# Rebalancing the last attention units: which engine sums the softmax weights, the order of score maxima on the tensor engine, warm-up matmuls, and the waits of the normalisation and of a weight split

A Trainium2 kernel in raw Bass, reviewed for correctness before it was run.

## The reference

~~~python
import numpy as np
import jax
import jax.numpy as jnp
def _softmax(x, axis=-1):
    return jax.nn.softmax(x, axis=axis)
def _gelu(x):
    return jax.nn.gelu(x, approximate=True)
def _silu(x):
    return jax.nn.silu(x)
def _sigmoid(x):
    return jax.nn.sigmoid(x)
def _layernorm(x, axis=-1, eps=1e-05):
    m = jnp.mean(x, axis=axis, keepdims=True)
    v = jnp.var(x, axis=axis, keepdims=True)
    return (x - m) / jnp.sqrt(v + eps)
def _scatter_add(tgt, idx, src, axis=0):
    return tgt.at[idx].add(src)
def _segment_sum(src, seg, n):
    return jax.ops.segment_sum(src, seg, n)
kernel_name = 'mk_sandwich_d1_jaxref_r4_e679bc'
def setup_inputs(seed: int=0):
    np.random.seed(seed)
    _w = jnp.asarray
    def _L0_attn_setup():
        import jax, jax.numpy as jnp
        import numpy as np
        HIDDEN = 512
        N_HEADS = 16
        HEAD_DIM = HIDDEN // N_HEADS
        BATCH = 2
        SEQ = 512
        key = jax.random.key(seed)
        ks = jax.random.split(key, 9)
        std = HIDDEN ** (-0.5)
        inp = {'hidden_states': jax.random.normal(ks[0], (BATCH, SEQ, HIDDEN), dtype=jnp.float32), 'q_w': jax.random.normal(ks[1], (HIDDEN, HIDDEN), dtype=jnp.float32) * std, 'k_w': jax.random.normal(ks[2], (HIDDEN, HIDDEN), dtype=jnp.float32) * std, 'v_w': jax.random.normal(ks[3], (HIDDEN, HIDDEN), dtype=jnp.float32) * std, 'o_w': jax.random.normal(ks[4], (HIDDEN, HIDDEN), dtype=jnp.float32) * std, 'q_b': jnp.zeros((HIDDEN,), dtype=jnp.float32), 'k_b': jnp.zeros((HIDDEN,), dtype=jnp.float32), 'v_b': jnp.zeros((HIDDEN,), dtype=jnp.float32), 'o_b': jnp.zeros((HIDDEN,), dtype=jnp.float32)}
        return inp
    _L0_attn_in = _L0_attn_setup()
    def _L0_ffn_setup():
        import jax, jax.numpy as jnp
        import numpy as np
        HIDDEN = 512
        INTER = 2048
        BATCH, LOCAL_SEQ = (2, 1024)
        key = jax.random.key(seed)
        k1, k2, k3 = jax.random.split(key, 3)
        h_shard = jax.random.normal(k1, (BATCH, LOCAL_SEQ, HIDDEN), dtype=jnp.float32)
        w_gate_up = jax.random.normal(k2, (2 * INTER, HIDDEN), dtype=jnp.float32) * 0.02
        w_down = jax.random.normal(k3, (HIDDEN, INTER), dtype=jnp.float32) * 0.02
        return {'h_shard': h_shard, 'w_gate_up': w_gate_up, 'w_down': w_down}
    _L0_ffn_in = _L0_ffn_setup()
    _d = {'L0_attn_hidden_states': _L0_attn_in['hidden_states'], 'L0_attn_q_w': _L0_attn_in['q_w'], 'L0_attn_k_w': _L0_attn_in['k_w'], 'L0_attn_v_w': _L0_attn_in['v_w'], 'L0_attn_o_w': _L0_attn_in['o_w'], 'L0_attn_q_b': _L0_attn_in['q_b'], 'L0_attn_k_b': _L0_attn_in['k_b'], 'L0_attn_v_b': _L0_attn_in['v_b'], 'L0_attn_o_b': _L0_attn_in['o_b'], 'L0_ffn_w_gate_up': _L0_ffn_in['w_gate_up'], 'L0_ffn_w_down': _L0_ffn_in['w_down']}
    _x0 = _d['L0_attn_hidden_states']
    _d['L0_attn_hidden_states'] = jax.random.normal(jax.random.fold_in(jax.random.key(seed), 1), (2, 1024, 512), dtype=_x0.dtype)
    del _x0
    return _d
def reference(L0_attn_hidden_states, L0_attn_q_w, L0_attn_k_w, L0_attn_v_w, L0_attn_o_w, L0_attn_q_b, L0_attn_k_b, L0_attn_v_b, L0_attn_o_b, L0_ffn_w_gate_up, L0_ffn_w_down):
    def _L0_attn_ref(hidden_states, q_w, k_w, v_w, o_w, q_b, k_b, v_b, o_b):
        import jax, jax.numpy as jnp
        import numpy as np
        HIDDEN = 512
        N_HEADS = 16
        HEAD_DIM = HIDDEN // N_HEADS
        BATCH = 2
        SEQ = 512
        b, s, _ = hidden_states.shape
        def proj(w, bias):
            y = hidden_states @ w.T + bias
            return y.reshape(b, s, N_HEADS, HEAD_DIM).transpose(0, 2, 1, 3)
        q = proj(q_w, q_b)
        k = proj(k_w, k_b)
        v = proj(v_w, v_b)
        scale = 1.0 / jnp.sqrt(jnp.float32(HEAD_DIM))
        scores = jnp.einsum('bhqd,bhkd->bhqk', q, k) * scale
        qi = jnp.arange(s)[:, None]
        ki = jnp.arange(s)[None, :]
        scores = jnp.where(ki > qi, -jnp.inf, scores)
        attn = jax.nn.softmax(scores.astype(jnp.float32), axis=-1).astype(q.dtype)
        out = jnp.einsum('bhqk,bhkd->bhqd', attn, v)
        out = out.transpose(0, 2, 1, 3).reshape(b, s, HIDDEN)
        return out @ o_w.T + o_b
    def _L0_ffn_ref(h_shard, w_gate_up, w_down):
        import jax, jax.numpy as jnp
        import numpy as np
        HIDDEN = 512
        INTER = 2048
        BATCH, LOCAL_SEQ = (2, 1024)
        batch, local_seq, hidden = h_shard.shape
        gate_up = jnp.einsum('bsh,oh->bso', h_shard, w_gate_up)
        gate, up = jnp.split(gate_up, 2, axis=-1)
        h = jax.nn.silu(gate) * up
        out = jnp.einsum('bsi,hi->bsh', h, w_down)
        return out
    x = L0_attn_hidden_states
    x = x + _layernorm(_L0_attn_ref(_layernorm(x, axis=-1), L0_attn_q_w, L0_attn_k_w, L0_attn_v_w, L0_attn_o_w, L0_attn_q_b, L0_attn_k_b, L0_attn_v_b, L0_attn_o_b), axis=-1)
    x = x + _layernorm(_L0_ffn_ref(_layernorm(x, axis=-1), L0_ffn_w_gate_up, L0_ffn_w_down), axis=-1)
    return x
_drawn_inputs = setup_inputs
def setup_inputs(seed=0):
    import zlib
    import numpy as np
    out = dict(_drawn_inputs(seed))
    spreads = {'L0_attn_q_b': (0.0, 0.1),
     'L0_attn_k_b': (0.0, 0.1),
     'L0_attn_v_b': (0.0, 0.1),
     'L0_attn_o_b': (0.0, 0.1)}
    factors = {}
    for name, (base, spread) in spreads.items():
        noise = np.random.default_rng([zlib.crc32(name.encode()), seed]).standard_normal(out[name].shape)
        drawn = base * np.exp(spread * noise) if base else spread * noise
        out[name] = jnp.asarray(drawn.astype(out[name].dtype))
    for name, factor in factors.items():
        out[name] = (out[name] * factor).astype(out[name].dtype)
    return out
~~~

## The kernel before

This version passed the check below.

Parts that the change does not touch are left out, as marked.

~~~python
import concourse.bass as bass
from concourse import mybir
from contextlib import ExitStack
import numpy as np
F32 = mybir.dt.float32
F32R = mybir.dt.float32r
BF16 = mybir.dt.bfloat16
ALU = mybir.AluOpType
ACT = mybir.ActivationFunctionType
P = 128
BATCH, SEQ, HID = 2, 1024, 512
HEADS, HD = 16, 32
INTER = 2048
KT = HID // P
TT = SEQ // P
CH = 512
NCH = SEQ // CH
UNITS = HEADS // 2
QK_ROWS = 3 * HD
ROWS = QK_ROWS + 2
SCALE = float(1.0 / np.sqrt(np.float32(HD)))
MASKED = -1.0e30
EPS = 1e-5
RING = 4
X_SLOTS = 5
DMA = 16
CHUNKS = INTER // P
BLK = 512
BLOCKS = BATCH * SEQ // BLK
BT = BLK // P
GU = 2 * P
SETS = 2
BUSY = 2 * P
BUSY_AT_TILE = {1: 7, 2: 7, 3: 7, TT + 15: 3}
HALF = P * TT // SETS
SET = ((0, 3, 4, 7), (1, 2, 5, 6))
FOUR = (slice(0, 4, 3), slice(1, 3))
ROUNDS = [
# ... lines 39 to 48 left out
NR = len(ROUNDS)
assert all(sum(n for _, _, n in pieces) * P == CH for pieces in ROUNDS)
assert sum(n for pieces in ROUNDS for _, _, n in pieces) == TT * (TT + 1) // 2
DIAGONALS = [sum(kt == t for kt, t, _ in pieces) for pieces in ROUNDS]
FIRST = (0, 3)
LAST_OF_Q0, LAST_OF_K0 = 2, 6
EARLY_VALUES, LATE_VALUES = (0, 1, 3, 2, 4), (5, 6, 7, 8)
RINGED = [r for r in range(NR) if r not in FIRST]
P_SLOTS = 4
ADDED_AFTER = {0: 1, 1: 3, 3: 4, 4: 4, 2: 5, 5: 6, 6: 7, 7: 8, 8: 10}
NADD = 10
MAXES = [(0, 2, 1), (0, 3, 1), (1, 3, 1), (1, 2, 1), (1, 1, 1), (0, 0, 1), (0, 1, 1), (1, 0, 1),
         (1, 4, 2), (0, 5, 2), (1, 5, 2), (1, 6, 2), (0, 4, 2), (0, 6, 2), (0, 7, 2), (1, 7, 2)]
assert sorted(m[:2] for m in MAXES) == [(h, t) for h in range(2) for t in range(TT)]
MAX_OFF = [sum(m[2] for m in MAXES[:n]) for n in range(len(MAXES))]
BANKS_MAX = sum(m[2] for m in MAXES)
BANKS_OF_LAST = MAXES[-1][2]
NEEDS_REST = TT
EARLY = 6
SPLIT_K = 2
STACK_DMAS = 6
ALL_UNITS = BATCH * UNITS
HI_OF_PARTS = (0, 4, 6)
LAG_X = 3
START = [("X", 0), ("X", 1), ("X", 2), ("X", 3), ("V", 0), ("X", 4), ("X", 5), ("P", (0, 0)), ("X", 6), ("X", 7), ("V", 1), ("P", (0, 1)),
# ... lines 74 to 76 left out
AFTER_MAXIMA, AFTER_ROWS = 6, 7
WIDE_VALUES = (5, AFTER_MAXIMA, AFTER_ROWS)
# ... lines 79 to 84 left out
START_AT = {item: sum(banks_of(*before) for before in START[:n]) for n, item in enumerate(START)}
START_USES = sum(banks_of(*item) for item in START)
assert all(START_AT[item] % RING + banks_of(*item) <= RING for item in START if item[0] == "M")
REST_TILES = {1: (0, 1), 2: (2, 3), 3: (4, 5), 4: (6, 7)}
REST_AFTER = 12
SUM_BANKS = 2
V_STEPS = (-1, -1, -1, 2, 4, 6, 8, 9)
LAG_T = (3, 3)
EARLY_CHUNKS, PARKED = 4, 2
STD = 5
PAIR1 = CHUNKS + STD
ALL_GU = PAIR1 + CHUNKS
B_SEQ = [("D", 13), ("D", 14), ("D", 15), ("D", 5), ("G", 0), ("D", 6), ("D", 7), ("G", 1), ("D", 0), ("D", 8), ("G", 2), ("D", 1), ("D", 9),
         ("G", 3), ("D", 2), ("D", 10), ("G", 4), ("D", 3), ("D", 11), ("D", 12), ("W", 0), ("D", 4)]
B_DOWNS = [c for kind, c in B_SEQ if kind == "D"]
assert sorted(B_DOWNS) == list(range(CHUNKS))
PAIR_RING = ((4, 6, 5, 7), (0, 2, 1, 3))
OUT_BANKS = ((0, 1, 2, 3), PAIR_RING[0], (4, 5, 6, 7), PAIR_RING[1])
S1, S2, S3, S4 = range(4)
T1, T3, T2, T4 = range(4)
T_STEPS = 8
T_MADE = {T1: 3, T3: 5, T2: 6, T4: 8}
T_HI_AFTER = {("D", 1): (0,), ("D", 9): (1,), ("D", 2): (2,), ("D", 10): (3,)}
T_REST_AFTER = {("D", 1): (0,), ("D", 9): (1,), ("D", 2): (2,), ("D", 10): (3,)}
T_STEPS_AFTER = {("D", 5): (0,), ("D", 6): (1, 2), ("D", 7): (3,), ("D", 8): (4, 5, 6, 7)}
PER_PAIR, SUMS = 7, 7
B_SLOTS = 4
WHOLE = ((0, 0, KT), (1, 0, KT))
AFTER_TILE = {("O", 0): (0, ((1, KT // 2, KT),)), ("O", 3): (1, WHOLE), ("O", 7): (2, ((0, 0, KT // 2),)), ("T", 4): (2, ((0, KT // 2, KT), (1, 0, KT))), ("T", 5): (3, ((0, 0, KT),)), ("T", 6): (3, ((1, 0, KT // 2),)),
              ("T", 7): (3, ((1, KT // 2, KT),))}
MID = [("V", t) for t, _s in enumerate(V_STEPS) if _s < 0]
END = []
# ... lines 117 to 124 left out
BEFORE_SUMS = 2
BETWEEN = {("V", 2): (0,), ("T", 4): (1, 2), ("V", 6): (3,)}
def has_sums(g):
    return g >= 0 and g % UNITS > 0
def row_uses(g):
    if g == UNITS:
        return 0
    return NCH + (banks_of("V", AFTER_ROWS) if g == 0 else 0)
def use_body(g):
    use = START_USES
    for before in range(g):
        use += row_uses(before) + (BANKS_MAX if before + 1 < ALL_UNITS else 0) + SUM_BANKS * has_sums(before) + len(REST_TILES.get(before, ()))
        if before % UNITS == UNITS - 1:
            use += NCH + SUM_BANKS + len(MID)
    return use
def maxima_ahead_of_sums(g):
    return 2 if g + 2 == ALL_UNITS else EARLY
def summed_by_pe(g):
    return {ALL_UNITS - 3: (7, 8), ALL_UNITS - 2: (7, 8), ALL_UNITS - 1: (7, 8)}.get(g, ())
def adds_ahead_of_pe(g):
    return NADD * g + (7 if summed_by_pe(g) else NADD)
def use_of_max(g, n):
    if g == 0:
        return START_AT["M", n]
    rest = len(REST_TILES.get(g - 1, ())) if n >= REST_AFTER else 0
    return use_body(g - 1) + row_uses(g - 1) + MAX_OFF[n] + (SUM_BANKS * has_sums(g - 1) if n >= maxima_ahead_of_sums(g - 1) else 0) + rest
def use_of_rest(g, t):
    return use_of_max(g + 1, REST_AFTER) - len(REST_TILES[g]) + REST_TILES[g].index(t)
def use_of_rows(g):
    return USE_MID - NCH if g == UNITS else use_body(g)
def use_of_sums(g):
    if g % UNITS < UNITS - 1:
        return use_body(g + 1) + NCH + (MAX_OFF[maxima_ahead_of_sums(g + 1)] if g + 2 < ALL_UNITS else 0)
    if g + 1 < ALL_UNITS:
        return USE_MID + BEFORE_SUMS
    return use_body(g) + NCH + SUM_BANKS
USE_MID = use_body(UNITS) - SUM_BANKS - len(MID)
USE_END = use_of_sums(ALL_UNITS - 1) + 2
USES = USE_END + len(END)
assert use_body(0) % 2 == 0
def late_of(g, c):
    return 1 if g == 1 else 2 + NCH * (g - 2) + c
def use_of_p(g, c):
    return START_AT["P", (g, c)]
def use_of_xt(e):
    return START_AT["X", e]
def use_of(kind, b, t):
    if kind == "V" and b == 0:
        return START_USES + NCH if t == AFTER_ROWS else START_AT["V", t]
    if kind == "V" or b == 0:
        n = MID.index((kind, t))
# ... lines 176 to 186 left out
def added(g, r):
    return NADD * g + ADDED_AFTER[r]
NORMS = TT + 2 * BATCH * TT
ROOTS = TT + 1 + BATCH * (TT + 1)
# ... lines 191 to 206 left out
def build(nc, x, qk_w, v_w, o_w, v_b, o_b, gu_w, dn_w, x1_dram, out):
    ctx = ExitStack()
    with ctx:
        def sb(stack, name, shape, dt=F32):
            return stack.enter_context(nc.sbuf_tensor(name, shape, dt))
        def sem(name):
            return ctx.enter_context(nc.semaphore(name))
# ... lines 214 to 222 left out
        with att:
            q_stack = sb(att, "q_stack", [P, 2, 2, SEQ], F32R)
            k_stack = sb(att, "k_stack", [P, 2, 2, SEQ], F32R)
            st_hi = sb(att, "st_hi", [P, NCH, CH], F32R)
            st_lo = sb(att, "st_lo", [P, NCH, CH], F32R)
            qk_raw = sb(att, "qk_raw", [P, KT * P])
            qk_hi = sb(att, "qk_hi", [P, 2, KT, P], F32R)
# ... lines 230 to 304 left out
        ps = ctx.enter_context(nc.psum_tensor("ps", [P, 8, CH], F32))
        ps_cols = ps.rearrange("p b c -> p (b c)")
        ST_BANK, ACC_BANK, LATE_BANK = RING, RING + 2, RING + 3
# ... lines 308 to 311 left out
        G_BANK, U_BANK = 4, 6
# ... lines 313 to 324 left out
        T_WHOLE = {0: (T1, 0, 0), 1: (T3, 0, 1), 3: (T2, 1, 1), 6: (T4, 1, 0)}
        T_LESS = {2: (T1, T3, T1, 2), 4: (T3, T2, T3, 4), 5: (T2, T2, T1, 5), 7: (T4, T4, T2, 7)}
# ... lines 327 to 411 left out
        def _(sp):
# ... lines 413 to 467 left out
            def residual(b, extra):
                sp.wait_ge(p_used, 2 * UNITS * (b + 1))
                sp.wait_ge(p_added, NADD * UNITS * (b + 1))
                if b + 1 < BATCH:
                    sp.wait_ge(m_loaded, DMA * (UNITS + 1))
# ... lines 473 to 589 left out
        def _(pool):
# ... lines 591 to 618 left out
            def add_up(g):
                def slot(r):
                    return p_ring[ring_slot(g, r)]
                pool.wait_ge(p_ready, scored(g, 0, 1))
                if g:
                    pool.wait_ge(bank_full, use_of_sums(g - 1) + SUM_BANKS)
                nc.gpsimd.tensor_copy(p_sum[:, :, 0:P], firsts[:, 0, :, 0:P]).then_inc(p_added, 1)
                pool.wait_ge(p_ready, scored(g, 1, 1))
                nc.gpsimd.tensor_tensor(p_sum[:, :, P:CH], firsts[:, 0, :, P:CH], slot(1)[:, :, 0:3 * P], ALU.add).then_inc(p_added, 1)
                pool.wait_ge(p_added, NADD * g + 2)
                nc.gpsimd.tensor_tensor(p_sum[:, :, 3 * P:CH], p_sum[:, :, 3 * P:CH], slot(1)[:, :, 3 * P:CH], ALU.add).then_inc(p_added, 1)
                if UNITS <= g < ALL_UNITS - 2:
                    of_tokens(g - UNITS)
                pool.wait_ge(p_ready, scored(g, 4, 1))
                nc.gpsimd.tensor_tensor(p_sum[:, :, CH:SEQ], firsts[:, 1], slot(4), ALU.add).then_inc(p_added, 1)
                pool.wait_ge(p_added, NADD * g + 4)
                ends = p_sum.rearrange("p h (a n) -> p h a n", n=CH)[:, :, :, 2 * P:CH]
                nc.gpsimd.tensor_tensor(ends, ends, slot(2).rearrange("p h (a n) -> p h a n", n=2 * P), ALU.add).then_inc(p_added, 1)
                for r in (5, 6) if summed_by_pe(g) else (5, 6, 7):
                    pool.wait_ge(p_ready, scored(g, r, 1))
                    pool.wait_ge(p_added, NADD * g + r)
                    nc.gpsimd.tensor_tensor(p_sum[:, :, CH:SEQ], p_sum[:, :, CH:SEQ], slot(r), ALU.add).then_inc(p_added, 1)
                if summed_by_pe(g):
                    return
                pool.wait_ge(p_ready, scored(g, 8, 1))
                pool.wait_ge(p_added, NADD * g + 8)
                nc.gpsimd.tensor_tensor(p_sum[:, :, 5 * P:SEQ], p_sum[:, :, 5 * P:SEQ], slot(8)[:, :, 0:3 * P], ALU.add).then_inc(p_added, 1)
                pool.wait_ge(p_added, NADD * g + 9)
                nc.gpsimd.tensor_tensor(p_sum[:, :, 7 * P:SEQ], p_sum[:, :, 7 * P:SEQ], slot(8)[:, :, 3 * P:CH], ALU.add).then_inc(p_added, 1)
            def split_attn(b, k):
                pool.wait_ge(bank_free, use_of_sums(b * UNITS + 2 * k + 1) + 2)
                split(xt_hi[:, b, k, :], xt_lo[:, b, k, :], attn[:, k, :], attn_split)
            def gu_rest(n):
                s = n % 2
# ... lines 653 to 700 left out
                if n == 0:
                    qk_rest(1)
                    pool.wait_ge(rest_summed, TT)
                    nc.gpsimd.tensor_scalar(rest_less[:, :], rest_sum[:, :], -1.0 / HID, None, ALU.mult).then_inc(rest_centre, 1)
                    qk_rest(2)
            for b in range(BATCH):
                for u in range(UNITS):
                    g = b * UNITS + u
                    if b + 1 < BATCH and u >= UNITS - 2:
                        k = u - (UNITS - 2)
                        pool.wait_ge(attn_part_hi, k + 1)
                        nc.gpsimd.tensor_tensor(xt_lo[:, b, k, :], attn[:, k, :], xt_hi[:, b, k, :].bitcast(F32), ALU.subtract).then_inc(attn_split, 1)
                    if g + 1 == ALL_UNITS:
                        pool.wait_ge(bank_full, use_of_sums(g - 1) + SUM_BANKS)
                        gu_rest(0)
                        pool.wait_ge(p_added, NADD * ALL_UNITS)
                        gu_rest(1)
                        of_tokens(T_STEPS - 2)
                    if g + 3 < ALL_UNITS:
                        qk_rest(g + 3)
                    if g + 1 < ALL_UNITS:
                        add_up(g)
                if b + 1 < BATCH:
                    split_attn(b, KT - 2)
                for t in range(TT):
                    e = b * TT + t
                    n = TT + e
                    pool.wait_ge(x_loaded[n % X_SLOTS], DMA * (n // X_SLOTS + 1))
                    pool.wait_ge(y_ready, e + 1)
                    if e >= 2:
                        pool.wait_ge(x1_stored[e % 2], DMA * (e // 2))
# ... lines 732 to 808 left out
        def _(act):
# ... lines 810 to 812 left out
            def hi_of_xt(b, t, use):
                act.wait_ge(bank_full, use + 1)
                nc.scalar.activation(xt_hi[:, b, :, t * P:(t + 1) * P], ps[:, use % RING].rearrange("p (k c) -> p k c", k=KT),
                                     ACT.Copy).then_inc(xt_hi_ready, 1)
            def hi_of_proj(g, c, use=None):
# ... lines 818 to 864 left out
            def exps(g, r):
                if r in FIRST:
                    if g:
                        act.wait_ge(p_used, used(g - 1, r))
                        act.wait_ge(p_added, added(g - 1, r + 1))
                    to = firsts[:, FIRST.index(r)]
                else:
                    before = ring_before(g, r)
                    if before is not None:
                        act.wait_ge(p_used, used(*before))
                        act.wait_ge(p_added, added(*before))
                    to = p_ring[ring_slot(g, r)]
                for h in range(2):
                    act.wait_ge(score_full, scored(g, r, h))
                    nc.scalar.activation(to[:, h], ps[:, score_bank(g, r, h)], ACT.Exp, scale=SCALE).then_inc(p_ready, 1)
            def copy_acc(g):
                act.wait_ge(p_used, 2 * (g + 1))
                if g:
                    act.wait_ge(bank_free, use_of_sums(g - 1) + SUM_BANKS)
                nc.scalar.activation(outs[:, :], ps[:, ACC_BANK], ACT.Copy).then_inc(acc_read, 1)
            def hi_of_attn(b, c):
                g = (b + 1) * UNITS - 1
# ... lines 887 to 1156 left out
        def _(vec):
# ... lines 1158 to 1178 left out
            def lo_of_xt(b, t, use):
                tiles_lo[0] += 1
                vec.wait_ge(xt_hi_ready, tiles_lo[0])
                cols = slice(t * P, (t + 1) * P)
                nc.vector.tensor_tensor(xt_lo[:, b, :, cols], ps[:, use % RING].rearrange("p (k c) -> p k c", k=KT),
                                        xt_hi[:, b, :, cols].bitcast(F32), ALU.subtract).then_inc(bank_free, 1)
            def lo_of_proj(g, c, use=None):
                vec.wait_ge(st_hi_ready, NCH * g + c + 1)
                bank, free = (LATE_BANK, late_free) if use is None else (use % RING, bank_free)
                nc.vector.scalar_tensor_tensor(st_lo[:, c, :], ps[:, bank], qk_bias[:, g % UNITS:g % UNITS + 1], st_hi[:, c, :].bitcast(F32),
                                               ALU.add, ALU.subtract).then_inc(free, 1)
            def values(b, t):
                use = use_of("V", b, t)
                vec.wait_ge(bank_full, use + 1)
                if b and t == 0:
                    vec.wait_ge(p_used, 2 * UNITS * b)
                nc.vector.tensor_tensor(v[:, t, :], ps[:, use % RING], v_bias[:, :], ALU.add).then_inc(bank_free, 1 if b else banks_of("V", t))
            def maxima(g, tiles):
                for n in tiles:
                    h, t, banks = MAXES[n]
                    first = use_of_max(g, n)
                    vec.wait_ge(bank_full, first + banks)
                    scores = ps_cols[:, first % RING * CH:first % RING * CH + (t + 1) * P]
                    nc.vector.tensor_tensor_reduce(out=scores, in0=scores, in1=mask_q[:, SEQ - (t + 1) * P:], scale=1.0, scalar=MASKED,
                                                   op0=ALU.add, op1=ALU.max, accum_out=m_full[:, t, h:h + 1]).then_inc(bank_free, banks)
            def negated(g):
                use = use_of_rows(g)
                vec.wait_ge(bank_free, use if g else use_of_max(0, len(MAXES) - 1) + BANKS_OF_LAST)
                negative = ps[:, use % RING, 0:2 * TT].rearrange("p (h t) -> p h t", h=2)
                m_hi, m_lo = (m_cols[:, n * 2 * TT:(n + 1) * 2 * TT].rearrange("p (h t) -> p h t", h=2) for n in range(2))
                m = m_full.rearrange("p t h -> p h t")
                nc.vector.tensor_scalar(negative.bitcast(F32R), m, -1.0, None, ALU.mult).then_inc(dve_unit, 1)
                vec.wait_ge(dve_unit, g + 1)
                nc.vector.tensor_copy(m_hi, negative).then_inc(m_ready, 1)
                nc.vector.scalar_tensor_tensor(m_lo, m, -1.0, negative, ALU.mult, ALU.subtract).then_inc(m_ready, 1)
            def max_rows(g):
                use = use_of_rows(g)
                vec.wait_ge(bank_full, use + NCH)
                if g:
                    vec.wait_ge(m_loaded, DMA * g)
                nc.vector.tensor_copy(m_rows, ps[0:2 * 2 * TT, use % RING, 0:P]).then_inc(m_copied, 1)
                vec.wait_ge(m_copied, g + 1)
                vec.sem_inc(bank_free, NCH)
            def normalise(g, c):
                use, w = use_of_sums(g), HALF // NCH
                cols = slice(c * w, (c + 1) * w) if c is not None else slice(0, HALF)
                fours = slice(c, c + 1) if c is not None else slice(0, NCH)
                vec.wait_ge(bank_full, use + SUM_BANKS)
                sums = ps[:, use % RING, cols]
                columns = ps[:, (use + 1) % RING, cols]
                vec.wait_ge(bank_free, use)
                blocks = w // HD if c is not None else HALF // HD
                step(nc.vector.transpose(columns, sums))
                step(nc.vector.reciprocal(inverse[:, 0:blocks], columns.rearrange("p (b r) -> p b r", r=HD)[:, :, 0]))
                step(nc.vector.transpose(sums, inverse[:, 0:blocks].unsqueeze(2).broadcast_to([P, blocks, HD])))
                to = attn[(g % 2) * 2 * HD:(g % 2 + 1) * 2 * HD, g % UNITS // 2].rearrange("p (a f n) -> p a f n", f=4, n=P)
                vec.wait_ge(acc_read, g + 1)
                for half in range(SETS):
                    part = slice(half * 2 * HD, (half + 1) * 2 * HD)
                    done = nc.vector.tensor_tensor(to[:, fours, FOUR[half]], outs[part, cols].rearrange("p (a f n) -> p a f n", f=2, n=P),
                                                   ps[part, use % RING, cols].rearrange("p (a f n) -> p a f n", f=2, n=P), ALU.mult)
                if c == 0:
                    done.then_inc(half_normalised, 1)
                else:
                    done.then_inc(bank_free, SUM_BANKS)
            def add_up(g):
                def slot(r):
                    return p_ring[ring_slot(g, r)]
                vec.wait_ge(p_ready, scored(g, 0, 1))
                nc.vector.tensor_copy(p_sum[:, :, 0:P], firsts[:, 0, :, 0:P]).then_inc(p_added, 1)
                vec.wait_ge(p_ready, scored(g, 1, 1))
                nc.vector.tensor_tensor(p_sum[:, :, P:CH], firsts[:, 0, :, P:CH], slot(1)[:, :, 0:3 * P], ALU.add).then_inc(p_added, 1)
                vec.wait_ge(p_added, NADD * g + 2)
                nc.vector.tensor_tensor(p_sum[:, :, 3 * P:CH], p_sum[:, :, 3 * P:CH], slot(1)[:, :, 3 * P:CH], ALU.add).then_inc(p_added, 1)
                vec.wait_ge(p_ready, scored(g, 4, 1))
                nc.vector.tensor_tensor(p_sum[:, :, CH:SEQ], firsts[:, 1], slot(4), ALU.add).then_inc(p_added, 1)
                vec.wait_ge(p_added, NADD * g + 4)
                ends = p_sum.rearrange("p h (a n) -> p h a n", n=CH)[:, :, :, 2 * P:CH]
                nc.vector.tensor_tensor(ends, ends, slot(2).rearrange("p h (a n) -> p h a n", n=2 * P), ALU.add).then_inc(p_added, 1)
                for r in (5, 6):
                    vec.wait_ge(p_ready, scored(g, r, 1))
                    vec.wait_ge(p_added, NADD * g + r)
                    nc.vector.tensor_tensor(p_sum[:, :, CH:SEQ], p_sum[:, :, CH:SEQ], slot(r), ALU.add).then_inc(p_added, 1)
            def lo_of_attn(b, c):
                vec.wait_ge(attn_hi_ready, NCH * b + c + 1)
                cols = slice(c * CH, (c + 1) * CH)
                nc.vector.tensor_tensor(xt_lo[:, b, KT - 1, cols], attn[:, KT - 1, cols], xt_hi[:, b, KT - 1, cols].bitcast(F32),
                                        ALU.subtract).then_inc(attn_last_split, 1)
            def lo_of_part(b, k):
                vec.wait_ge(attn_part_hi, (KT - 1) * b + k)
                nc.vector.tensor_tensor(xt_lo[:, b, k, :], attn[:, k, :], xt_hi[:, b, k, :].bitcast(F32), ALU.subtract).then_inc(attn_split, 1)
            def body(g):
# ... lines 1271 to 1277 left out
                if g == 0:
                    scales_of_rest()
                    values(0, AFTER_ROWS)
                if not ahead:
                    for k in range(KT - 2):
                        lo_of_part(BATCH - 1, k)
                if ahead:
                    maxima(g + 1, range(maxima_ahead_of_sums(g)))
                if projected and g != UNITS:
                    lo_of_proj(g + 2, 0)
                if not ahead:
                    normalise(g - 1, None)
                    add_up(g)
# ... lines 1291 to 1295 left out
                if projected:
                    lo_of_proj(g + 2, 1)
                for t in REST_TILES.get(g, ()):
                    lo_of_xt(1, t, use_of_rest(g, t))
                if ahead:
# ... lines 1301 to 1316 left out
            def residual(b):
# ... lines 1318 to 1320 left out
                for t in range(TT + lag):
                    e, e1 = b * TT + t, b * TT + t - 1
                    first, second = t < TT, 1 <= t <= TT
                    if first:
                        use = use_of("O", b, t)
                        vec.wait_ge(bank_full, use + 1)
                        if t == 0:
                            vec.wait_ge(o_bias_loaded, DMA * (b + 1))
                        nc.vector.tensor_tensor(y[:, e % 2, :], ps[:, use % RING], o_bias, ALU.add).then_inc(bank_free, 1)
                    if b + 1 == BATCH and t == TT + 2:
                        hidden(0)
# ... lines 1332 to 1532 left out
        def _(pe):
            def three(dst, hi, lo, r_hi, r_lo, start, stop):
                nc.tensor.matmul(dst, hi, r_hi, start=start, stop=False)
                nc.tensor.matmul(dst, hi, r_lo, start=False, stop=False)
                return nc.tensor.matmul(dst, lo, r_hi, start=False, stop=stop)
            def keep_busy(bank, turns):
                for _ in range(turns):
                    nc.tensor.matmul(ps[:, bank, 0:BUSY], ident_bf[:, :], mask_q[:, 0:BUSY], start=True, stop=True)
            def ring(use):
                if use >= RING:
                    pe.wait_ge(bank_free, use - RING + 1)
                return ps[:, use % RING]
            def transpose_x(n, use):
# ... lines 1546 to 1581 left out
            def first_pass(g, n):
# ... lines 1583 to 1589 left out
                for half in range(banks):
                    bank = ps[:, (use + half) % RING]
                    width = min(CH, (t + 1) * P - half * CH)
                    last = nc.tensor.matmul(bank[:, 0:width], q_stack[0:QK_ROWS, s, h, t * P:(t + 1) * P],
                                            k_stack[0:QK_ROWS, s, h, half * CH:half * CH + width], start=True, stop=True)
                last.then_inc(bank_full, banks)
            def transpose_maxima(g):
                pe.wait_ge(m_ready, 2 * (g + 1))
                use = use_of_rows(g)
                ring(use + NCH - 1)
                nc.tensor.matmul(ps[0:2 * 2 * TT, use % RING, 0:P], m_cols[:, :], ident_r[:, :], start=True, stop=True).then_inc(bank_full, NCH)
            def scores(g, r):
                s = g % 2
                if r == 0:
                    pe.wait_ge(m_loaded, DMA * (g + 1))
                for h in range(2):
# ... lines 1606 to 1612 left out
                    for kt, t, n in ROUNDS[r]:
                        if kt == t:
                            diagonals.append(at_col)
                        last = nc.tensor.matmul(bank[:, at_col:at_col + n * P], k_stack[0:ROWS, s, h, kt * P:(kt + 1) * P],
                                                q_stack[0:ROWS, s, h, t * P:(t + n) * P], start=at_col == 0, stop=not DIAGONALS[r])
                        at_col += n * P
                    if len(diagonals) == 1:
# ... lines 1620 to 1625 left out
            def by_round(g, r, bank, left, start, stop):
                p = firsts[:, FIRST.index(r)] if r in FIRST else p_ring[ring_slot(g, r)]
                at_tile = 0
                for kt, t, n in ROUNDS[r]:
                    for half in range(SETS):
                        mine = [q for q in range(t, t + n) if q in SET[half]]
                        if not mine:
                            continue
                        j, jn = SET[half].index(mine[0]), len(mine)
# ... lines 1635 to 1642 left out
            def values(g, rounds):
                u = g % UNITS
                if rounds[0] == 0:
                    if u == 0:
                        pe.wait_ge(bank_free, use_of("V", g // UNITS, TT - 1) + 1)
                    if g:
                        pe.wait_ge(acc_read, g)
                pe.wait_ge(p_ready, scored(g, max(rounds), 1))
                for r in rounds:
# ... lines 1652 to 1654 left out
            def sums_of_round(g, r, start=False, stop=False):
                pe.wait_ge(p_ready, scored(g, r, 1))
                return by_round(g, r, use_of_sums(g) % RING, lambda kt, h: ones[:, :], start, stop)
            def sums_of_added(g, fours, start, stop):
                pe.wait_ge(p_added, adds_ahead_of_pe(g))
                cols = slice(fours.start * 2 * P, fours.stop * 2 * P)
                for half in range(SETS):
                    for h in range(2):
                        rows = slice((half * 2 + h) * HD, (half * 2 + h + 1) * HD)
                        moving = p_sum[:, h].rearrange("p (a f n) -> p a f n", f=4, n=P)[:, fours, FOUR[half]]
                        last = nc.tensor.matmul(ps[rows, use_of_sums(g) % RING, cols], ones[:, :], moving, start=start, stop=stop)
                return last
            def total(g):
                ring(use_of_sums(g))
                rounds = summed_by_pe(g)
                if rounds:
                    sums_of_added(g, slice(1, 2), True, False)
                    for r in rounds:
                        last = sums_of_round(g, r)
                    last.then_inc(p_added, NADD * (g + 1) - adds_ahead_of_pe(g))
                sums_of_added(g, slice(0, 1 if rounds else 2), not rounds, True).then_inc(bank_full, SUM_BANKS)
            def body(g):
                ahead, projected = g + 1 < ALL_UNITS, g + 2 < ALL_UNITS
                def maxima_of_next(*tiles):
                    for n in tiles if ahead else ():
                        first_pass(g + 1, n)
                def project_next(c, *ks):
                    if projected:
                        project(g + 2, c, ks)
                if g and g != UNITS:
                    project_next(0, 0, 1, 2)
                if projected and g != UNITS:
                    transpose_maxima(g)
                if g == 0:
                    values_of(AFTER_ROWS)
                if not ahead:
                    transpose_maxima(g)
                if has_sums(g):
                    values(g - 1, LATE_VALUES)
                if not projected:
                    pe.wait_ge(late_free, late_of(ALL_UNITS - 1, 1))
                if not ahead:
                    keep_busy(LATE_BANK, 3)
                    total(g - 1)
                elif not projected:
                    keep_busy(LATE_BANK, 4)
                    transpose_maxima(g)
                    keep_busy(LATE_BANK, 4)
                    maxima_of_next(0, 1)
                    total(g - 1)
                    keep_busy(LATE_BANK, 4)
                if g == UNITS:
                    scores(g, 0)
                    maxima_of_next(0, 1, 2)
                    scores(g, 1)
                    project_next(1, 0)
                    maxima_of_next(3)
                    scores(g, 2)
                    project_next(1, 1)
                    maxima_of_next(4, 5, 6)
                elif projected:
                    maxima_of_next(0)
                    project_next(0, 3)
                    maxima_of_next(1, 2)
                    scores(g, 0)
                    maxima_of_next(3, 4, 5)
                    scores(g, 1)
                else:
                    scores(g, 0)
                    maxima_of_next(2, 3)
                    scores(g, 1)
                    maxima_of_next(4, 5)
                if has_sums(g) and projected:
                    if g == 1:
                        pe.wait_ge(vo_split, 2 * KT)
                    total(g - 1)
                if not projected and ahead:
                    scores(g, 2)
                    maxima_of_next(6)
                    values(g, (0,))
                    scores(g, 3)
                    maxima_of_next(7)
                    values(g, (1,))
                    maxima_of_next(8)
                    scores(g, 4)
                    maxima_of_next(9)
                    values(g, (3,))
                    maxima_of_next(10)
                    scores(g, 5)
                    values(g, (2,))
                    maxima_of_next(11)
                    values(g, (4,))
                    maxima_of_next(12)
                    scores(g, 6)
                    maxima_of_next(13)
                    scores(g, 7)
                    maxima_of_next(14, 15)
                    scores(g, 8)
                    return
                if not ahead:
                    scores(g, 2)
                    scores(g, 3)
                    values(g, (0, 1))
                    scores(g, 4)
                    scores(g, 5)
                    values(g, (3, 2, 4))
                    scores(g, 6)
                    scores(g, 7)
                    values(g, (5, 6))
                    scores(g, 8)
                    ring(use_of_sums(g))
                    sums_of_added(g, slice(1, 2), True, False)
                    sums_of_added(g, slice(0, 1), False, False)
                    sums_of_round(g, 7).then_inc(p_added, NADD * (g + 1) - adds_ahead_of_pe(g))
                    values(g, (7,))
                    sums_of_round(g, 8, stop=True).then_inc(bank_full, SUM_BANKS)
                    values(g, (8,))
                    return
                if g != UNITS:
                    maxima_of_next(6)
                    scores(g, 2)
                    project_next(1, 0, 1)
                maxima_of_next(7)
                scores(g, 3)
                project_next(1, 2)
                maxima_of_next(8)
                scores(g, 4)
                maxima_of_next(9)
                project_next(1, 3)
                maxima_of_next(10)
                scores(g, 5)
                maxima_of_next(11)
                values(g, EARLY_VALUES[:3])
                for t in REST_TILES.get(g, ()):
                    transpose_rest(t, use_of_rest(g, t))
                values(g, EARLY_VALUES[3:])
                scores(g, 6)
                maxima_of_next(12, 13)
                scores(g, 7)
                maxima_of_next(14)
                scores(g, 8)
                maxima_of_next(15)
            def values_of(t):
                pe.wait_ge(bank_free, use_of_xt(t) + 1)
                tokens_by_weights(0, t, vw_hi, vw_lo, use_of("V", 0, t), banks_of("V", t))
            def residual(b, order, extra):
                for n, (kind, t) in enumerate(order):
                    if kind == "V":
                        tokens_by_weights(b + 1, t, vw_hi, vw_lo, use_of("V", b + 1, t))
                    elif kind == "O":
                        if t == 0:
                            pe.wait_ge(attn_split, (KT - 1) * (b + 1))
                        if t % (TT // NCH) == 0:
                            pe.wait_ge(attn_last_split, NCH * b + t // (TT // NCH) + 1)
                        tokens_by_weights(b, t, ow_hi, ow_lo, use_of("O", b, t))
                    else:
                        transpose_x(TT + b * TT + t, use_of("T", b, t))
                    extra(kind, t)
            def gate_and_up(n, pieces=WHOLE):
# ... lines 1814 to 1822 left out
                for part, k0, k1 in pieces:
                    bank = (0, 2)[part] if blk else (G_BANK, U_BANK)[part]
                    if n == 0 and part:
                        pe.wait_ge(acc_read, ALL_UNITS)
                    for k in range(k0, k1):
                        w = slice(k * GU + part * P, k * GU + (part + 1) * P)
# ... lines 1829 to 1831 left out
            def down(n, first=False, final=False):
                m, banks = down_of(n), OUT_BANKS[down_of(n) // CHUNKS]
                if n == 0:
                    pe.wait_ge(bank_free, USES - (USES - 1 - banks[0]) % RING)
                    keep_busy(banks[0], 10)
                pe.wait_ge(h_ready, n + 1)
                pe.wait_ge(dn_split, m + 1)
                if first and m:
                    pe.wait_ge(acc_out, 2 * BT)
                for t in range(BT):
                    if n == 0:
                        pe.wait_ge(bank_free, USES - (USES - 1 - banks[t]) % RING)
                    cols = slice(t * P, (t + 1) * P)
                    last = three(ps[:, banks[t]], h_hi[:, n % 2, cols], h_lo[:, n % 2, cols], dn_hi[:, m % 2], dn_lo[:, m % 2], first, final)
# ... lines 1846 to 1862 left out
            def pair_products(n):
# ... lines 1864 to 1880 left out
                product(ring[0], of_a(0), of_x(0, 0))
                if not begins:
                    pe.wait_ge(pair_sum, SUMS * c - 6)
                product(ring[1], of_s(S2), of_t(T2))
                pe.wait_ge(h_ready, n)
                product(ring[2], of_s(S3), of_t(T3))
                if not begins:
                    pe.wait_ge(b_ready, c)
                product(ring[3], of_s(S1), of_t(T1))
# ... lines 1890 to 1917 left out
            for kind, t in START:
# ... lines 1919 to 1922 left out
                elif kind == "P":
                    pe.wait_ge(bank_free, use_of_xt((t[1] + 1) * TT // NCH - 1) + 1)
                    project(t[0], t[1], range(KT), use_of_p(*t))
                elif kind == "M":
# ... lines 1927 to 1973 left out
def kernel(**inputs):
# ... lines 1975 to 1996 left out
    args = [nc.dram_tensor(k, v.shape, _mybir.dt.from_np(v.dtype), kind="ExternalInput").ap() for k, v in arrays.items()]
    x1 = nc.dram_tensor("x1_dram", (BATCH * SEQ, HID), _mybir.dt.float32, kind="Internal").ap()
    out = nc.dram_tensor("out", (BATCH * SEQ, HID), _mybir.dt.float32, kind="ExternalOutput").ap()
# ... lines 2000 to 2003 left out
~~~

## The change

The change tunes the tail of the attention phase. Unit 14 hands one more round of its softmax denominators to the tensor engine, so GpSimd finishes earlier there. The first-pass score matmuls of the next unit move earlier between value products in units 8 and 14, and six throwaway matmuls keep the array clocked while the last unit waits for its maxima. The normalisation waits for the copied accumulator before its transposes in every unit but the last, and GpSimd's second gate/up split starts only when the first half of the last attention slice is split.

~~~diff
--- before.py
+++ after.py
@@ -139,11 +139,11 @@
     return use
 def maxima_ahead_of_sums(g):
     return 2 if g + 2 == ALL_UNITS else EARLY
 def summed_by_pe(g):
-    return {ALL_UNITS - 3: (7, 8), ALL_UNITS - 2: (7, 8), ALL_UNITS - 1: (7, 8)}.get(g, ())
+    return {ALL_UNITS - 3: (7, 8), ALL_UNITS - 2: (6, 7, 8), ALL_UNITS - 1: (7, 8)}.get(g, ())
 def adds_ahead_of_pe(g):
-    return NADD * g + (7 if summed_by_pe(g) else NADD)
+    return NADD * g + min(summed_by_pe(g), default=NADD)
 def use_of_max(g, n):
     if g == 0:
         return START_AT["M", n]
     rest = len(REST_TILES.get(g - 1, ())) if n >= REST_AFTER else 0
@@ -633,9 +633,9 @@
                 nc.gpsimd.tensor_tensor(p_sum[:, :, CH:SEQ], firsts[:, 1], slot(4), ALU.add).then_inc(p_added, 1)
                 pool.wait_ge(p_added, NADD * g + 4)
                 ends = p_sum.rearrange("p h (a n) -> p h a n", n=CH)[:, :, :, 2 * P:CH]
                 nc.gpsimd.tensor_tensor(ends, ends, slot(2).rearrange("p h (a n) -> p h a n", n=2 * P), ALU.add).then_inc(p_added, 1)
-                for r in (5, 6) if summed_by_pe(g) else (5, 6, 7):
+                for r in [r for r in (5, 6, 7) if r not in summed_by_pe(g)]:
                     pool.wait_ge(p_ready, scored(g, r, 1))
                     pool.wait_ge(p_added, NADD * g + r)
                     nc.gpsimd.tensor_tensor(p_sum[:, :, CH:SEQ], p_sum[:, :, CH:SEQ], slot(r), ALU.add).then_inc(p_added, 1)
                 if summed_by_pe(g):
@@ -712,9 +712,9 @@
                         nc.gpsimd.tensor_tensor(xt_lo[:, b, k, :], attn[:, k, :], xt_hi[:, b, k, :].bitcast(F32), ALU.subtract).then_inc(attn_split, 1)
                     if g + 1 == ALL_UNITS:
                         pool.wait_ge(bank_full, use_of_sums(g - 1) + SUM_BANKS)
                         gu_rest(0)
-                        pool.wait_ge(p_added, NADD * ALL_UNITS)
+                        pool.wait_ge(attn_last_split, NCH * (BATCH - 1) + 1)
                         gu_rest(1)
                         of_tokens(T_STEPS - 2)
                     if g + 3 < ALL_UNITS:
                         qk_rest(g + 3)
@@ -1223,17 +1223,20 @@
                 use, w = use_of_sums(g), HALF // NCH
                 cols = slice(c * w, (c + 1) * w) if c is not None else slice(0, HALF)
                 fours = slice(c, c + 1) if c is not None else slice(0, NCH)
                 vec.wait_ge(bank_full, use + SUM_BANKS)
+                if g + 1 < ALL_UNITS:
+                    vec.wait_ge(acc_read, g + 1)
                 sums = ps[:, use % RING, cols]
                 columns = ps[:, (use + 1) % RING, cols]
                 vec.wait_ge(bank_free, use)
                 blocks = w // HD if c is not None else HALF // HD
                 step(nc.vector.transpose(columns, sums))
                 step(nc.vector.reciprocal(inverse[:, 0:blocks], columns.rearrange("p (b r) -> p b r", r=HD)[:, :, 0]))
                 step(nc.vector.transpose(sums, inverse[:, 0:blocks].unsqueeze(2).broadcast_to([P, blocks, HD])))
                 to = attn[(g % 2) * 2 * HD:(g % 2 + 1) * 2 * HD, g % UNITS // 2].rearrange("p (a f n) -> p a f n", f=4, n=P)
-                vec.wait_ge(acc_read, g + 1)
+                if g + 1 == ALL_UNITS:
+                    vec.wait_ge(acc_read, g + 1)
                 for half in range(SETS):
                     part = slice(half * 2 * HD, (half + 1) * 2 * HD)
                     done = nc.vector.tensor_tensor(to[:, fours, FOUR[half]], outs[part, cols].rearrange("p (a f n) -> p a f n", f=2, n=P),
                                                    ps[part, use % RING, cols].rearrange("p (a f n) -> p a f n", f=2, n=P), ALU.mult)
@@ -1687,8 +1690,10 @@
                     transpose_maxima(g)
                 if g == 0:
                     values_of(AFTER_ROWS)
                 if not ahead:
+                    ring(use_of_rows(g) + NCH - 1)
+                    keep_busy((use_of_rows(g) + 1) % RING, 6)
                     transpose_maxima(g)
                 if has_sums(g):
                     values(g - 1, LATE_VALUES)
                 if not projected:
@@ -1740,17 +1745,18 @@
                     maxima_of_next(9)
                     values(g, (3,))
                     maxima_of_next(10)
                     scores(g, 5)
+                    maxima_of_next(11)
                     values(g, (2,))
-                    maxima_of_next(11)
+                    maxima_of_next(12)
                     values(g, (4,))
-                    maxima_of_next(12)
                     scores(g, 6)
                     maxima_of_next(13)
                     scores(g, 7)
-                    maxima_of_next(14, 15)
+                    maxima_of_next(14)
                     scores(g, 8)
+                    maxima_of_next(15)
                     return
                 if not ahead:
                     scores(g, 2)
                     scores(g, 3)
@@ -1786,11 +1792,16 @@
                 maxima_of_next(11)
                 values(g, EARLY_VALUES[:3])
                 for t in REST_TILES.get(g, ()):
                     transpose_rest(t, use_of_rest(g, t))
+                if g == UNITS:
+                    maxima_of_next(12)
                 values(g, EARLY_VALUES[3:])
+                if g == UNITS:
+                    maxima_of_next(13)
                 scores(g, 6)
-                maxima_of_next(12, 13)
+                if g != UNITS:
+                    maxima_of_next(12, 13)
                 scores(g, 7)
                 maxima_of_next(14)
                 scores(g, 8)
                 maxima_of_next(15)
~~~

## The check

The check is the build for the chip, then a run in the instruction-level simulator with its race detector on. The run must end, and the outputs must be finite and agree with the reference within bounds. The ways it can end:

A. it passes
B. a data race: two accesses to the same memory (SBUF, PSUM or DRAM) that nothing orders, a PSUM bank conflict among them
C. a semaphore race: a wait that different increments can meet, or an increment or clear that is not ordered with a wait and can change what the wait sees
D. deadlock or hang: instructions wait on each other for ever, whether the build finds the cycle, the simulator stops, or the run times out
E. NaN or inf turns up in an output or on the way
F. wrong values: finite, but they differ from the reference by more than the check allows
G. a read of memory that was never written or still holds another tile's data, or an access out of bounds
H. the build refuses the kernel: no space, an operand or instruction that the hardware rules do not allow, or a check of the builder such as low-precision accumulation
I. the chip stops the program with an error

## The review, before the run

Constants used: `ALL_UNITS` is 16, `NADD` 10, `RING` 4, `NCH` 2 and `SUM_BANKS` 2.

**`p_added` in unit 14.** `adds_ahead_of_pe(14)` becomes 146.
- GpSimd makes the copy, two adds for round 1, one for round 4, one for `ends` and one for round 5. That is six increments, and then it returns.
- PE waits for 146 in `sums_of_added` and adds `NADD * (g + 1) - adds_ahead_of_pe(g)` = 4, reaching 150.
- Units 13 and 15 still give 7 + 3. The `(5, 6)` loop in the Vector `add_up` matches `summed_by_pe(15)`.
- An empty tuple gives `NADD` through `default`.

**Ring slot of round (14, 6).** PE now reads it late, in `total(14)`.
- Seven ringed rounds over four slots make (15, 2) its next writer.
- That `exps` waits for `added(14, 6)` = 147. The count stands at 146 until PE's +4, which rides on the last round matmul, so the overwrite is ordered.
- `total(14)` precedes every score of unit 15 on PE, so there is no cycle.

**PSUM accumulation of sums(14).** The old add of round 6 covered `CH:SEQ`, so its columns lie inside the half opened by `sums_of_added(g, slice(1, 2), True, False)`. Rounds 6, 7 and 8 accumulate there. The other half finds its bits cleared and overwrites, as it did before.

**`p_sum` reuse.** The Vector `add_up(15)` follows `normalise(14)`, which waits for `bank_full` of those sums. This is safe.

**New warm-up matmuls.** Let U = `use_body(15)`.
- They write bank (U+1)%4, whose previous tenant is use U-3, the second bank of maximum 14.
- `ring(use_of_rows(g) + NCH - 1)` waits for `bank_free` >= U-2, which maximum 14 reaches on completion.
- Maximum 15 occupies U-2 and U-1, and `negated(15)` uses bank U%4. Both are other banks.
- Sums(14) takes U+2 and U+3. The next access to this bank is the `columns` transpose of `normalise(15)` at U+5, behind a later `bank_full`.
- The same `ring` wait already stood inside `transpose_maxima`, and `negated(15)` needs an even larger count, so it adds no dependency.

**Reordered maxima.** The ring order on PE stays rows, maxima and sums in the same sequence, so use numbers still match.
- In unit 14, maximum 12 needs maximum 10 freed before `values(g, (4,))`. Vector needs nothing later from PE for that. `copy_acc(13)` is already done, because `values(14, (0,))` waited for `acc_read`.
- In unit 8, maximum 13 now precedes `scores(g, 6)` and needs maximum 11 freed.
- Rest tiles are numbered directly ahead of maximum 12, and `lo_of_proj(g + 2, 1)` stands directly before them in the Vector body. Maxima up to 11 should therefore precede that wait. These Vector lines are not shown, so this place deserves the least trust.
- Maximum 14, which needs maximum 12 freed, still follows scores 7.

**`normalise`.** The `acc_read` wait moves earlier on the same engine, so the read of `outs` stays covered.
- `copy_acc(g)` needs `p_used` from late values that PE issues before `total(g)`, plus `bank_free` from `normalise(g - 1)`.
- Nothing visible outside Vector consumes the transposes before the final multiply, so no cycle arises.

**GpSimd's wait for `attn_last_split` >= 3.** Only `lo_of_attn` is seen to increment it, on Vector, and the third increment is (1, 0).
- That follows `normalise(15, 0)`, which waits for the `bank_full` raised after `sums_of_round(g, 8)`. PE has by then raised `p_added` to 160, so the new wait implies the old one and no memory ordering is lost.
- The chain to it runs through PE, ACT and Vector. The only GpSimd work it could be missing is `gu_rest(1)` and `of_tokens(6)`, which feed the FFN.
- PE's first use of gate/up chunk 1 follows `("O", 3)`, itself behind this semaphore.

**Numerics.** The same terms are summed, one round through PE in fp32 PSUM, as rounds 7 and 8 already were. Shapes and dtypes are those of existing calls.

Chances: A 0.88, B 0.03, C 0.02, D 0.04, E 0.005, F 0.01, G 0.005, H 0.01, I 0.00.

Forecast: A

## The result

The version passed the check. It also gave the right result on a Trainium2 chip.

## An earlier try

An earlier version of this change failed with a data race:

~~~text
PsumBankConflict: PSUM bank conflict (core 0): DVE WRITE(ps) and the earlier PE WRITE(ps) both use PSUM bank 0, partitions 0-31, and nothing orders them: the earlier instruction is PE instruction #2448 and engine DVE is only synchronized with PE instructions through #2442. Two engines may not access one 2048-byte PSUM bank within the same 32-partition quadrant at the same time, reads included and whether or not their bytes overlap (here partitions 0-127 on PE and 0-127 on DVE): the bank is one single-ported RAM per partition and the hardware does not arbitrate. On trn2 the NEFF runs to completion and NRT reports TRAINIUM_NC_ERROR_TYPE_PSUM_COLLISION (NRT_EXEC_COMPLETED_WITH_ERR, code 1004), a colliding read can return corrupted data and a colliding Activation or DVE write is mostly dropped; measured for every pairing of a PE write, an Activation read or write and a DVE read or write in one block, clean across quadrants and across banks. Order the two with a semaphore wait, or put them on different banks. (neuron-cc's scheduler fences such pairs, in a pass concourse does not run; Tile serializes the accesses to each PSUM bank.)
[cut]
~~~

From that version to this one:

~~~diff
--- before.py
+++ after.py
@@ -1686,19 +1686,19 @@
                         project(g + 2, c, ks)
                 if g and g != UNITS:
                     project_next(0, 0, 1, 2)
                 if projected and g != UNITS:
                     transpose_maxima(g)
                 if g == 0:
                     values_of(AFTER_ROWS)
                 if not ahead:
                     ring(use_of_rows(g) + NCH - 1)
-                    keep_busy(use_of_rows(g) % RING, 6)
+                    keep_busy((use_of_rows(g) + 1) % RING, 6)
                     transpose_maxima(g)
                 if has_sums(g):
                     values(g - 1, LATE_VALUES)
                 if not projected:
                     pe.wait_ge(late_free, late_of(ALL_UNITS - 1, 1))
                 if not ahead:
                     keep_busy(LATE_BANK, 3)
                     total(g - 1)
                 elif not projected:
~~~

## Which parts matter

Each of these was run through the same check:

- the change without its part at lines 637 to 716 (from `for r in (5, 6) if summed_by_pe(g) else (5, 6, 7):`) of the kernel before: failed with a data race ("RaceCondition: Single-core race (core 0) / READ(p_sum) without proper synchronization with prior op WRITE(p_sum) which is Pool instruction #203, but this READ is only synchronized with Pool instructions through #202. / Prior Instruction I-1382 :  PL TensorTensor wait:S[p_added]>=146 out=[dt.float32@p_sum_set+512:[[2048, 128], [1024, 2], [1, 512]]] in=[dt.float32@p_sum_set+512:[[2048, 128], [1024, 2], [1, 512]], dt.float32@p_own_set:[[2048, 128], [1, 1024]]] op=AluOpType.add  update:S[p_added]++1")
- the change without its part at lines 1227 to 1227 (from `sums = ps[:, use % RING, cols]`) of the kernel before: failed with a data race ("RaceCondition: Single-core race (core 0) / READ(outs) without proper synchronization with prior op WRITE(outs) which is Activation instruction #264, but this READ is only synchronized with Activation instructions through #262. / Prior Instruction I-2699 : ACT Activation wait:S[bank_free]>=258 out=[dt.float32@outs_set:[[512, 128], [1, 512]]] in=[dt.float32@ps_set+3072:[[4096, 128], [1, 512]], 0, 1, 0] func=ActivationFunctionType.Copy  update:S[acc_read]++1")
- the change without its part at lines 1235 to 1691 (from `vec.wait_ge(acc_read, g + 1)`) of the kernel before: passed the check

## Why

**The bank of the warm-up matmuls.** This place decided between the earlier try and this version. Let U = `use_of_rows(15)`. `negated(15)` writes bank U%4 from the Vector engine. Its only wait before that write is `vec.wait_ge(bank_free, use if g else ...)`, which says nothing about tensor-engine work issued after maximum 15.

The earlier try put the warm-ups on that bank with `keep_busy(use_of_rows(g) % RING, 6)` and failed with `PsumBankConflict` on bank 0. Its Vector write was synchronized through PE instruction #2442, and the conflicting PE write was #2448. That gap fits the six warm-ups that follow the last matmul of maximum 15. The message does not name the Vector instruction. Bank and position point to `negated`.

This version writes bank (U+1)%4. The rows reserve U and U+1, but `transpose_maxima` and `max_rows` touch only `use % RING`.
- Before: the last tenant is use U-3, the second bank of maximum 14. `ring(use_of_rows(g) + NCH - 1)` waits for `bank_free` >= U-2, which maximum 14 supplies when Vector is done with it.
- Beside: maximum 15 holds U-2 and U-1, and sums of unit 14 take U+2 and U+3.
- After: the next user is `columns` of `normalise(15)` at U+5, behind `vec.wait_ge(bank_full, use + SUM_BANKS)`.

The version without lines 1235 to 1691 lacks these six warm-ups and also passed, so they carry no data.

**The split of the unit-14 sums.** `adds_ahead_of_pe(14)` is now 140 + 6 = 146, and GpSimd must stop after six increments, the opening copy included. The new loop `[r for r in (5, 6, 7) if r not in summed_by_pe(g)]` leaves only round 5.

The run with the old loop and the old GpSimd wait shows the slip. An add waiting for `p_added` >= 146, which is 10·14 + 6 and so round 6 of unit 14, still writes `p_sum`. The tensor engine reads `p_sum` at the same count of 146. The report names an unordered READ of `p_sum` against that write.

The rest of the count also closes. PE adds `NADD * (g + 1) - adds_ahead_of_pe(g)` = 4 on its last round matmul and reaches 150. If the four slots rotate in round order (`ring_slot` is left out), the slot of round (14, 6) goes next to (15, 2), whose `exps` waits for `added(14, 6)` = 147. That value is reached only by the PE increment. The removed add covered `CH:SEQ`, so the round's columns lie in the half opened by `sums_of_added(g, slice(1, 2), True, False)`.

**The `acc_read` wait.** Every unit reads `outs` in `normalise` and needs `copy_acc(g)` finished. The late wait is now kept only for `g + 1 == ALL_UNITS`, so the early one must cover the others. Without it the detector reported READ(`outs`) against the `Copy` activation that raises `acc_read`. The run that kept the unconditional late wait as well passed, so narrowing the late wait is not needed for correctness. The early wait adds no visible cycle. Between the two positions stand only Vector's own `step` instructions and a wait on `bank_free`.

**What is not settled.** The reordered maxima were not run alone. By ring numbers, maximum 12 of unit 15 needs maximum 10 freed, and maximum 13 of unit 9 needs maximum 11 freed. The full run shows that these are met.

GpSimd's wait on `attn_last_split` >= 3 was reverted only together with the add loop, whose race came first, so it has no verdict of its own. By the visible code it follows the last round sums of unit 15, after `p_added` reaches 160. Parts of that chain, in `hi_of_attn` and at the calls of `normalise(15, 0)` and `lo_of_attn`, are left out. No time was shown, so any gain in speed is open.

## On a chip

The chip run is reported right, but one right run proves less about ordering than the race detector does. By the Trainium skill's PSUM page, two engines on one bank and quadrant collide only if their accesses overlap in time. The hardware does not arbitrate them, so an unordered pair like the one in the earlier try could come out clean in one run and corrupt in another.

## The review in hindsight

The forecast was right. The deciding step was the bank count for the warm-ups: "Maximum 15 occupies U-2 and U-1, and `negated(15)` uses bank U%4. Both are other banks." That names the exact bank on which the earlier try collided. The `p_added` count was also worked out fully, with six GpSimd increments against a wait for 146. The run with the old loop broke at that number.

The remark that the moved `acc_read` wait keeps the read of `outs` covered is borne out too: the full version passes, and dropping the early wait gives a race on `outs`.

The runs show no flaw in the argument. The review placed its least trust in the reordered maxima of unit 8, where lines are left out. The runs show that the bank choice, the add loop and the early wait were places where a small slip failed. The review had closed all three with numbers or a line.

## What to carry to other kernels

When throwaway matmuls are added to PSUM, treat them as real writes. List every engine's use of that bank before, beside and after, because a Vector write that waits only on Vector's own progress is not ordered against them. The Trainium skill's PSUM page makes the bank and quadrant the unit to guard, whether or not the two accesses touch the same bytes.

When a share of a sum moves between engines, change the producer's loop, the consumer's wait count and the make-up increment together, and check all three with numbers for the affected trip. When a wait is split by a condition, confirm that each case still has one ahead of the read.
